# A change to a kernel

A Trainium2 kernel in raw Bass. Each change is traced through the code before it is run; then its result is given, and at the end why.

## The inputs

From the reference program:

~~~python
kernel_name = 'mk_lm_tower_d1_tok_ids512_r4_b3e938'
~~~

The reference program's inputs, by name, type and shape:

~~~text
x: int32 [32, 96]
L0_tok_emb: float32 [8000, 128]
L0_tok_Wq: float32 [128, 128]
L0_tok_bq: float32 [128]
L0_tok_Wk: float32 [128, 128]
L0_tok_bk: float32 [128]
L0_tok_Wv: float32 [128, 128]
L0_tok_bv: float32 [128]
L0_tok_attn_scale: float32 [128]
L0_tok_Wo: float32 [128, 128]
L0_tok_bo: float32 [128]
L0_tok_g1: float32 [128]
L0_tok_beta1: float32 [128]
L0_tok_W1: float32 [128, 512]
L0_tok_bf1: float32 [512]
L0_tok_W2: float32 [512, 128]
L0_tok_bf2: float32 [128]
L0_tok_g2: float32 [128]
L0_tok_beta2: float32 [128]
L0_attn_Wq: float32 [1024, 128]
L0_attn_Wk: float32 [1024, 128]
L0_attn_Wv: float32 [1024, 128]
L0_attn_Wo: float32 [128, 1024]
L0_ffn_ln1_g: float32 [128]
L0_ffn_ln1_b: float32 [128]
L0_ffn_Wr: float32 [128, 64]
L0_ffn_codebook: float32 [64, 64]
L0_ffn_W1: float32 [64, 128, 512]
L0_ffn_b1: float32 [64, 512]
L0_ffn_W2: float32 [64, 512, 128]
L0_ffn_b2: float32 [64, 128]
L0_ffn_Ws1: float32 [128, 256]
L0_ffn_bs1: float32 [256]
L0_ffn_Ws2: float32 [256, 128]
L0_ffn_bs2: float32 [128]
L0_ffn_ffln_g: float32 [128]
L0_ffn_ffln_b: float32 [128]
L0_ffn_Wf1: float32 [128, 512]
L0_ffn_bf1: float32 [512]
L0_ffn_Wf2: float32 [512, 128]
L0_ffn_bf2: float32 [128]
~~~

## The kernel

This version passes the check below. Parts that the changes do not touch are left out, as marked.

~~~python
from contextlib import ExitStack
import concourse.bass as bass
import numpy as np
from concourse import mybir
F32 = mybir.dt.float32
BF16 = mybir.dt.bfloat16
I32 = mybir.dt.int32
U32 = mybir.dt.uint32
ACT = mybir.ActivationFunctionType
ALU = mybir.AluOpType
AX = mybir.AxisListType
B, N, D = 32, 96, 128
G = 2
PAIRS = B // G
TN = G * N
T = B * N
VOCAB, DFF, H = 8000, 512, 8
FC = DFF // D
E, DR, TOPK, DSH = 64, 64, 2, 256
SC2 = DSH // D
TILE = 128
SLOTS = 16
ROWS_AHEAD = 8
# ... lines 24 to 26 left out
MOST = -(-((T * TOPK - E) // TILE + E - FIXED) // BLOCK)
MAXT = FIXED + MOST * BLOCK
# ... lines 29 to 31 left out
NT = T // TILE
NB = NT // G
NBT = G * TILE
RELAY = BLOCK + 1
PAGES = E * T // TILE
FILLS = PAIRS
FILLS_AHEAD = 4
HALF = T // FILLS // 2
DC = D + 1
# ... lines 41 to 61 left out
FIRST, PAST = -1, PAIRS + 6
SHARED_EARLY = 3
BIG_ORDER = [
# ... lines 65 to 69 left out
T_ORDER = [
    (2, "p1_turn"), (5, "tn_turn"), (3, "xa_turn"), (0, "xs_turn"), (2, "x1_turn"),
]
YA_ORDER = [
    (3, "ffn2"), (2, "attend1"), (5, "router"), (5, "logits"), (1, "v_rows"), (5, "ranks"),
# ... lines 75 to 83 left out
def at(n, k, stage, *which):
    if 0 <= n - k < PAIRS:
        stage(n - k, *which)
def at_end(n, k, stage, *which):
    if n - k == PAIRS - 1:
        stage(*which)
def numbered(order):
    found = {}
    for n in range(FIRST, PAST):
        for k, what in order:
            if 0 <= n - k < PAIRS and (n - k == PAIRS - 1 or not what.startswith("shared")):
                found[what, n - k] = len(found)
    return found
BIG_USE, T_USE, YA_USE = (numbered(order) for order in (BIG_ORDER, T_ORDER, YA_ORDER))
for j in range(SHARED_EARLY, NB - SHARED_LATE):
    BIG_USE[f"shared {j}", PAIRS - 1] = len(BIG_USE)
def program(nc, io, out):
    with ExitStack() as ctx:
# ... lines 102 to 105 left out
        rows_dram = nc.dram_tensor("rows_dram", ((PAGES + 1) * TILE, DC), F32).ap()
# ... lines 107 to 115 left out
        iota_e = sb("iota_e", [128, E])
# ... lines 117 to 136 left out
        cbT = sb("cbT", [DR, E])
# ... lines 138 to 157 left out
        res = sb("res", [128, PAIRS, G, D])
        xr = res[:, :, :, :].rearrange("p a g d -> p (a g d)")[:, 0:NT * D].rearrange("p (j n) -> p j n", j=NB)
        hall = sb("hall", [D, PAIRS, TN])
        gaps = sb("gaps", [N, PAIRS * G])
        gaps_t = sb("gaps_t", [128, NT])
# ... lines 163 to 165 left out
        rows_now = sb("rows_now", [N, G * TOPK, DC])
        slots = sb("slots", [N, PAIRS * G * TOPK], I32)
# ... lines 168 to 185 left out
        xaT = sb("xaT", [D, TN])
        gT = sb("gT", [D, H, TN])
        gT_cols = gT[:, :, :].rearrange("p h n -> p (h n)")
        eo = [gT_cols[:, r * D:(r + 1) * D] for r in range(ROWS_AHEAD)]
        vv_all = sb("vv", [128, G * H * D])
        vv = vv_all[0:N, :].rearrange("p (g d) -> p g d", g=G)
        pr_all = kept[:, 2 * H * D:].rearrange("p (a n) -> p a n", n=N)
        ysh = kept[:, 0:NT * D].rearrange("p (j n) -> p j n", j=NB)
        pr = pr_all[0:N, :, :]
        prT_all = sb("prT", [128, G * H * N])
        prT = prT_all[0:N, :].rearrange("p (a n) -> p a n", n=N)
        hrow = [prT_all[:, r * DC:(r + 1) * DC] for r in range(ROWS_AHEAD)]
        mx2 = sb("mx2", [N, G * H])
        es2 = sb("es2", [N, G * H])
        rs2 = sb("rs2", [N, G * H])
        tn = sb("tn", [N, G, D])
        rT = sb("rT", [DR, TN])
        top = sb("top", [N, G, 8])
        topi = sb("topi", [N, G, 8], U32)
        topf = sb("topf", [N, PAIRS * G * TOPK])
        oh = sb("oh", [N, G, TOPK, E])
        ohs = sb("ohs", [N, G, E])
        cums = sb("cums", [N, G, E])
        cum = cums[:, 0, :]
        rjunk = sb("rjunk", [N, G * TOPK, E])
        rank = sb("rank", [N, G * TOPK])
        slotf = sb("slotf", [N, PAIRS * G * TOPK])
        stat = {n: sb("stat_" + n, [N, G, 6]) for n in ("x1", "x2", "h0", "h1")}
        mv = {n: sb("mv_" + n, [N, G, 2]) for n in ("x1", "x2", "h0", "h1")}
        rstd = {n: sb("rstd_" + n, [N, G]) for n in ("x1", "x2", "h0")}
        ve = {n: sb("ve_" + n, [N, G]) for n in ("x1", "x2", "h0")}
        ve_h = sb("ve_h", [N, 3 * G])
        rstd_h = sb("rstd_h", [N, 3 * G])
        grow = sb("grow", [N, G])
        cntf = sb("cntf", [MAXT, E])
        cnti = sb("cnti", [MAXT, E], I32)
        ntf = sb("ntf", [MAXT, E])
        tend = sb("tend", [MAXT, E])
        le = sb("le", [MAXT, E])
        lejunk = sb("lejunk", [MAXT, E])
        tcol = sb("tcol", [MAXT, 8])
        ui = sb("ui", [MAXT, 1], I32)
        tinfo = sb("tinfo", [MAXT, 4])
        ttab = sb("ttab", [1, 2 * MAXT + 2], I32)
        toff = sb("toff", [TILE, ROWS_AHEAD], I32)
        hbT = sb("hbT", [D, 2, TILE])
        act_h = sb("act_h", [D, 2, DFF])
        zeros = act_h[:, :, :].rearrange("p a n -> p (a n)")
        ring = [arena[:, i * CW:(i + 1) * CW] for i in range(TRING)]
        er = arena[:, 0:NT * TOPK * D].rearrange("p (a j d) -> p a j d", a=NB, j=G * TOPK)
        sh = act_h[:, :, :].rearrange("p i (c n) -> p i c n", c=SC2)
        of = sb("of", [128, G, D])
        fh = vv_all[:, 4 * D:4 * D + FC * NBT].rearrange("p (c n) -> p c n", c=FC)
        rh = [vv_all[:, i * D:(i + 2) * D].rearrange("p (g d) -> p g d", g=G) for i in (2, 12, 14)]
        fT = prT_all[:, 10 * D:12 * D]
        hm1 = vv_all[:, 0:2 * D].rearrange("p (g d) -> p g d", g=G)
        fn = gT_cols[:, 8 * D:10 * D].rearrange("p (g d) -> p g d", g=G)
        fstat = sb("fstat", [128, G, 6])
        fmv = sb("fmv", [128, G, 2])
        fve = sb("fve", [128, G])
        frstd = sb("frstd", [128, G])
        b_s, b_qk, b_o, b_t, b_y = ps("b_s"), ps("b_qk"), ps("b_o"), ps("b_t"), ps("b_y")
        big = [ps("big0"), ps("big1"), ps("big2")]
        p_score = b_s[:, 0:SPLIT * N].rearrange("p (s n) -> p s n", s=SPLIT)
        p_q = b_qk[:, 0:TN]
        p_k = b_qk[:, TN:2 * TN]
        p_vp = b_y[0:N, 0:G * D].rearrange("p (g n) -> p g n", g=G)
        p_rT = b_y[0:DR, 0:TN]
        p_lg = b_y[0:N, 288:288 + G * E].rearrange("p (g e) -> p g e", g=G)
        p_att = b_y[0:N, 0:G * VC].rearrange("p (g n) -> p g n", g=G)
        p_y = b_y[0:N, 0:G * D].rearrange("p (g n) -> p g n", g=G)
        p_ranks = b_y[0:N, 320:320 + G * E]
        p_rank = p_ranks.rearrange("p (g n) -> p g n", g=G)
        p_o = b_o[0:N, 0:G * D].rearrange("p (g n) -> p g n", g=G)
        s = {n: ctx.enter_context(nc.semaphore("s_" + n)) for n in [
            "ids", "ld_a", "ld_b", "late", "consts", "gate", "pool_c", "setup_mm", "setup",
            "raw_mm", "raw_ev", "emb0", "emb1", "emb2", "xs", "kept", "xs_t", "qk", "queries", "add", "tanh", "score",
            "nmax", "exp1", "p1t", "vp", "att", "x1h", "x1_t", "x1T", "f", "y2",
            "h0_rows", "xa", "xa_t", "hg", "hv", "s2", "rs2", "pn",
            "nmax2", "halved", "t2", "o_init", "att2", "res", "tn", "tn_t", "r", "lg",
# ... lines 266 to 272 stand in the diff
            "fT", "f1", "fa", "f2", "of", "out"]}
        s_w = [s[f"w{i}"] for i in range(SLOTS)]
        s_h, s_st = ([s[f"{n}{r}"] for r in range(ROWS_AHEAD)] for n in ("h", "st"))
        s_big = [s["big0_ev"], s["big1_ev"], s["big2_ev"]]
        block = ctx.enter_context(nc.Block())
        def gate(eng, sem, value):
            eng.wait_ge(sem, value)
            eng.sem_inc(s["gate"], 1)
        def bank(p, what):
            return big[BIG_USE[what, p] % 3]
        def bank_free(p, what):
            use = BIG_USE[what, p]
            return s_big[use % 3], use // 3
        def big_read(p, what):
            use = BIG_USE[what, p]
            return s_big[use % 3], use // 3 + 1
        def shared_bank(j):
            return bank(PAIRS - 1, f"shared {j}") if j < NB - SHARED_LATE else big[j % 2]
# ... lines 291 to 296 stand in the diff
            return (t if known(t) else FIXED + t[1]) % size
        def uses(t, size):
            if known(t):
                return t // size + 1
            r = FIXED + t[1]
            return t[0] + len(range(r % size, FIXED, size)) + 1
        def later(t, n):
            return t + n if t + n < FIXED else (0, t + n - FIXED)
        def result_sem(j):
            return j if j < SINGLE else SINGLE + (j - SINGLE) // 2
        def next_tile(t):
            if known(t):
                return t + 1 if t + 1 < FIXED else (0, 0)
            return (t[0], t[1] + 1) if t[1] + 1 < BLOCK else (t[0] + 1, 0)
        def tile_less(t, n):
            if known(t):
                return t - n
            if t[1] >= n:
                return (t[0], t[1] - n)
            return (t[0] - 1, t[1] - n + BLOCK) if not known(t[0]) or t[0] > 0 else FIXED + t[1] - n
        def load_rows(eng, t):
            r = of_ring(t, ROWS_AHEAD)
            page = eng.value_load(ttab[0:1, bass.ds(number(t) + (MAXT + 2), 1)], min_val=0, max_val=PAGES)
            eng.dma_start(hrow[r], rows_dram.rearrange("(t p) c -> t p c", p=TILE)[bass.ds(page, 1), :, :]
                         .rearrange("a p c -> (a p) c")).then_inc(s_h[r], 16)
        def of_pair(t, p):
            return t[:, bass.ds(p * G * TOPK, G * TOPK)]
        def pair_of(t, p):
            return t[0:N, bass.ds(p, 1), :, :].rearrange("p a g d -> p (a g) d")
        @block.sync
        def _(sp):
            def load(dst, src, sem):
                sp.dma_start(dst, src).then_inc(sem, 16)
            load(tok_i[:, :], io["x"], s["ids"])
            load(ident[:, :], io["ident"], s["ld_a"])
            load(pe_rows[:, :], io["pe"], s["ld_a"])
            load(wqk[:, 0, :], io["L0_tok_Wq"], s["ld_a"])
            load(wqk[:, 1, :], io["L0_tok_Wk"], s["ld_a"])
            load(cols[:, :], io["cols"], s["ld_a"])
            sp.wait_ge(s["emb0"], 16 * G)
            load(wvT[:, :], io["tok_WvT"], s["ld_b"])
            load(wo[:, :], io["L0_tok_Wo"], s["ld_b"])
            for n in ROWS:
                load(rows[n][:, :], io["row_" + n].partition_broadcast(128), s["ld_b"])
            for i, n in enumerate(["Wq", "Wk", "Wv", "WoT"]):
                load(raw[:, i, :].rearrange("p (h d) -> p h d", h=H),
                     io["attn_" + n].rearrange("(h k) d -> k h d", h=H), s["late"])
            load(w1[:, :], io["L0_tok_W1"], s["late"])
            load(w2[:, :, :], io["L0_tok_W2"].rearrange("(c p) n -> p c n", p=D), s["late"])
            load(mask[:, :], io["mask"], s["late"])
            load(wr[:, :], io["L0_ffn_Wr"], s["late"])
            load(cbT[:, :], io["cbT"], s["late"])
            load(tri[:, :], io["tri"], s["late"])
            load(shift_eye[:, :], io["shift_eye"], s["late"])
            load(ws1[:, :], io["L0_ffn_Ws1"], s["late"])
            load(ws2[:, :, :], io["L0_ffn_Ws2"].rearrange("(c p) n -> p c n", p=D), s["late"])
# ... lines 353 to 380 stand in the diff
                slot = of_ring(t, SLOTS)
                e = sp.value_load(ttab[0:1, bass.ds(number(t), 1)], min_val=0, max_val=E - 1)
                sp.dma_start(wslot[:, slot, :], io["wpack"][bass.ds(e, 1), :, :]).then_inc(s_w[slot], 16)
            def next_expert(t):
                if known(t):
                    sp.wait_ge(s["eo"], t + 1)
                else:
                    gate(sp, s["eo"], number(t) + 1)
                load_expert(later(t, SLOTS) if known(t) else (t[0] + 1, t[1]))
            for t in range(ROWS_FIRST):
                load_expert(t)
            sp.wait_ge(s["scat"], 16 * TOPK * B)
            load_rows(sp, 0)
            for t in range(1, ROWS_AHEAD):
                load_rows(sp, t)
                load_expert(t + ROWS_FIRST - 1)
            for t in range(ROWS_AHEAD + ROWS_FIRST - 1, SLOTS):
                load_expert(t)
            for t in range(FIXED):
                if t == BLOCK:
                    sp.wait_ge(s["x_st"], 16 * PAIRS)
                    load(xr.rearrange("p j (g d) -> p (j g) d", g=G), x_dram.rearrange("(q r) d -> r q d", r=TILE),
                         s["x_back"])
                if t + SLOTS < FIXED + BLOCK:
                    next_expert(t)
            blocks = blocks_less(sp, 0)
            with sp.Fori(0, blocks - 1) as v:
                for r in range(BLOCK):
                    next_expert((v, r))
            for r in range(ROWS_AHEAD):
                gate(sp, s_st[of_ring((0, r), ROWS_AHEAD)], (blocks + (uses((0, r), ROWS_AHEAD) - 1)) * 16)
            def load_results(first, past):
                load(er[:, first:past, :, :].rearrange("p a (g k) d -> p (a g) (k d)", k=TOPK),
                     eo_dram.rearrange("(q r k) d -> r q (k d)", r=TILE, k=TOPK)[:, first * G:past * G, :],
                     s[f"er{result_sem(first)}"])
            for j in range(SINGLE):
                load_results(j, j + 1)
            for j in range(SINGLE, NB, 2):
                load_results(j, j + 2)
            def store_out(p):
                gate(sp, s["of"], p + 1)
                sp.dma_start(out.rearrange("b n d -> (b n) d")[bass.ds(p * NBT, NBT), :]
                             .rearrange("(g r) d -> r g d", g=G), of[:, :, :]).then_inc(s["out"], 16)
            store_out(0)
            with sp.Fori(1, NB) as p:
                store_out(p)
            sp.wait_ge(s["out"], 16 * NB)
        @block.gpsimd
        def _(pool):
            pool.memset(apad[:, :], 0.0).then_inc(s["pool_c"], 1)
            pool.memset(vrow[:, :, :], 1.0).then_inc(s["pool_c"], 1)
            pool.memset(ones[:, :], 1.0).then_inc(s["pool_c"], 1)
            pool.memset(halves[:, 0:2 * G], -0.5).then_inc(s["pool_c"], 1)
            def gather_rows(dst, index, sem):
                pool.indirect_dma_start(
                    dst, None, io["L0_tok_emb"], bass.IndirectOffsetOnAxis(ap=index.bitcast(U32), axis=0),
                    bounds_check=VOCAB - 1, oob_is_err=False).then_inc(sem, 16)
            pool.wait_ge(s["ids"], 17)
            for p in range(EARLY):
                for g in range(G):
                    b = p * G + g
                    gather_rows(res[0:N, p, g, :], eidx[:, b:b + 1], s[f"emb{p}"])
            pool.memset(halves[:, 2 * G:], 0.5)
            pool.memset(base_e[:, :], float(np.exp(1.0 / TEMP)))
            pool.memset(fhalf[:, :], -0.5).then_inc(s["pool_c"], 1)
            pool.memset(cum, 0.0).then_inc(s["pool_c"], 1)
            pool.iota(choice[:, :], [[TOPK * N, B], [1, TOPK]], base=-NO_ID, channel_multiplier=TOPK,
                      allow_small_or_imprecise_dtypes=True).then_inc(s["pool_c"], 1)
            pool.iota(iota_e[:, :], [[1, E]], base=0, channel_multiplier=0,
                      allow_small_or_imprecise_dtypes=True).then_inc(s["pool_c"], 1)
            pool.iota(iota_t[:, :], [[1, 1]], base=0, channel_multiplier=1,
                      allow_small_or_imprecise_dtypes=True).then_inc(s["pool_c"], 1)
            pool.memset(zeros, 0.0).then_inc(s["zeros"], 1)
            def setup(p):
                if p:
                    return
                pool.wait_ge(s["late"], 16 * 15)
                pool.tensor_copy(ident_h[:, :], ident[0:N, 0:N])
                pool.tensor_copy(mask_h[:, :], mask[:, :]).then_inc(s["halved"], 1)
            def keep_x(p):
                if p == 0:
                    pool.wait_ge(s["setup"], 1)
                pool.wait_ge(s["xs"], p + 1)
                pool.tensor_tensor(pair_of(res, p), xs[:, :, :], v_bias[:, :].unsqueeze(1).to_broadcast([N, G, D]),
                                   ALU.add).then_inc(s["kept"], 1)
            def gather_emb(p, g):
                if p < EARLY:
                    return
                if g == 0:
                    wait(pool, s["xs"], p if p > EARLY else 0)
                b = p * G + g
                gather_rows(emb[:, g, :], eidx[:, b:b + 1], s["emb2"])
            def root(p, n):
                pool.wait_ge(s["var_" + n], p + 1)
                pool.tensor_tensor(rstd[n][:, :], ve[n][:, :], halves[:, 0:G], ALU.pow)\
                    .then_inc(s["rstd_" + n], 1)
            def roots_h1(p):
                pool.wait_ge(s["var_h1"], p + 1)
                pool.tensor_tensor(rstd_h[:, :], ve_h[:, :], halves[:, :], ALU.pow).then_inc(s["rstd_h1"], 1)
            def normalise(p, k):
                pool.wait_ge(s["rs2"], 4 * p + k + 1)
                v = pr[:, 4 * k:4 * k + 4, :]
                pool.tensor_tensor(v, v, rs2[:, 4 * k:4 * k + 4].unsqueeze(2).to_broadcast([N, 4, N]),
                                   ALU.mult).then_inc(s["pn"], 1)
            def residual(p):
                pool.wait_ge(s["tn"], p + 1)
                for g in range(G):
                    last = pool.tensor_scalar(pair_of(res, p)[:, g, :], tn[:, g, :], grow[:, g:g + 1],
                                              mv["h1"][:, g, 0:1], ALU.mult, ALU.add)
                last.then_inc(s["res"], 1)
            def cum_pair(p):
                pool.wait_ge(s["rank_ps"], p + 1)
                pool.tensor_tensor(cums[:, 0, :], cums[:, 1, :], ohs[:, 1, :], ALU.add).then_inc(s["cum"], 1)
            def both_hot(p):
                wait(pool, s["cum"], p)
                pool.wait_ge(s["hot"], p + 1)
                pool.tensor_tensor(ohs[:, :, :], oh[:, :, 0, :], oh[:, :, 1, :], ALU.add).then_inc(s["ohs"], 1)
            def counted(p):
                pool.wait_ge(s["ohs"], p + 1)
                pool.tensor_tensor(cums[:, 1, :], cums[:, 0, :], ohs[:, 0, :], ALU.add).then_inc(s["oh"], 1)
            def keep_rows(p):
                wait(pool, s["scat"], p * 16 * G * TOPK)
                pool.wait_ge(s["tn"], p + 1)
                pool.tensor_copy(rows_now[:, :, 0:D].rearrange("p (g k) d -> p g k d", g=G),
                                 tn[:, :, :].unsqueeze(2).to_broadcast([N, G, TOPK, D]))
                pool.tensor_copy(rows_now[:, :, D], of_pair(choice, p)).then_inc(s["tid"], 1)
# ... lines 507 to 513 stand in the diff
                    at_col = p * G * TOPK + j
                    pool.indirect_dma_start(
                        rows_dram, bass.IndirectOffsetOnAxis(ap=slots[:, at_col:at_col + 1].bitcast(U32), axis=0),
                        rows_now[:, j, :], None, bounds_check=E * T - 1,
                        oob_is_err=False).then_inc(s["scat"], 16)
            def body(n):
                at(n, 0, keep_x)
                at(n, -1, gather_emb, 0)
                at(n, 4, normalise, 3)
                at(n, 2, root, "x1")
                at(n, 5, both_hot)
                at(n, 5, counted)
                at(n, -1, gather_emb, 1)
                at(n, 5, keep_rows)
                at(n, 3, normalise, 0)
                at(n, 4, roots_h1)
                at(n, 5, scatter_rows, 0)
                at(n, 5, cum_pair)
                at(n, 4, residual)
                at(n, 2, setup)
                at(n, 2, root, "x2")
                at(n, 3, normalise, 1)
                at(n, 2, root, "h0")
                at(n, 3, normalise, 2)
                at(n, 5, scatter_rows, 1)
            in_turns(body)
            def store_rows(t):
                if known(t):
                    pool.wait_ge(s["eo"], t + 1)
                else:
                    gate(pool, s["eo"], number(t) + 1)
                r = of_ring(t, ROWS_AHEAD)
                pool.indirect_dma_start(
                    eo_dram, bass.IndirectOffsetOnAxis(ap=toff[:, r:r + 1].bitcast(U32), axis=0),
                    eo[r], None, bounds_check=TOPK * T - 1, oob_is_err=False).then_inc(s_st[r], 16)
            def weigh():
                pool.wait_ge(s["gaps_t"], 1)
                pool.tensor_tensor(gap_e[:, :], base_e[:, :], gaps_t[:, :], ALU.pow).then_inc(s["gap_e"], 1)
            for t in range(FIXED):
                store_rows(t)
                if t == RELAY + 3:
                    weigh()
            blocks = blocks_less(pool, 0)
            with pool.Fori(0, blocks) as v:
                for r in range(BLOCK):
                    store_rows((v, r))
            def rstd_last(j):
                pool.wait_ge(s["fve"], j + 1)
                pool.tensor_tensor(frstd[:, :], fve[:, :], fhalf[:, :], ALU.pow).then_inc(s["frstd"], 1)
            for j in range(NB):
                rstd_last(j)
        @block.scalar
        def _(act):
            act.preload_act_table(ACT.Exp)
            def tanh(p, c):
                act.wait_ge(s["add"], p * CH + c + 1)
                v = ring[c % TRING]
                act.activation(v, v, ACT.Tanh).then_inc(s["tanh"], 1)
            def xT_copy(p):
                wait(act, s["qk"], p)
                wait(act, s["vp"], p)
                act.wait_ge(s["xs_t"], p + 1)
                act.activation(xT[:, :], b_t[:, 0:TN], ACT.Identity).then_inc(s["t_ev"], 1)
            def exp1(p):
                wait(act, s["p1t"], p)
                act.wait_ge(s["nmax"], p + 1)
                for x in range(SPLIT):
                    last = act.activation(p1[:, x, :], p_score[:, x, :], ACT.Exp, bias=nmax[:, x:x + 1])
                last.then_inc(s["exp1"], 1)
            def x1T_affine(p):
                wait(act, s["y2"], p)
                act.wait_ge(s["x1_t"], p + 1)
                act.activation(x1T[:, :], b_t[:, 0:TN], ACT.Identity, bias=beta1, scale=g1).then_inc(s["x1T"], 1)
                act.activation(x1bT[:, :], b_t[:, 0:TN], ACT.Identity, bias=b1f2[:, :], scale=g1)\
                    .then_inc(s["t_ev"], 1)
            def relu(p, k):
                wait(act, s["y2"], p)
                act.wait_ge(s["f"], 2 * p + k + 1)
                for j in range(2):
                    c = 2 * k + j
                    last = act.activation(hid[:, c, :], bank(p, f"ffn1 {k}")[:, j * TN:(j + 1) * TN], ACT.Relu,
                                          bias=bf1[:, c:c + 1])
                last.then_inc(big_read(p, f"ffn1 {k}")[0], 1)
            def products(p):
                if p:
                    return
                for i in range(4):
                    act.wait_ge(s["raw_mm"], i + 1)
                    act.activation((mh if i < 2 else vo)[:, (i % 2) * 512:(i % 2 + 1) * 512],
                                   [big[0], big[1], big[2], b_o][i][:, :], ACT.Identity,
                                   scale=-SCALE if i < 2 else 1.0).then_inc(s["raw_ev"], 1)
            def xaT_copy(p):
                wait(act, s["hv"], 4 * p)
                wait(act, s["s2"], 4 * p)
                act.wait_ge(s["xa_t"], p + 1)
                act.activation(xaT[:, :], b_t[:, 0:TN], ACT.Identity).then_inc(s["t_ev"], 1)
            def g_copy(p, k):
                wait(act, s["s2"], 4 * p - 1 + k // 2)
                act.wait_ge(s["hg"], 4 * p + k + 1)
                act.activation(gT[:, 2 * k:2 * k + 2, :].rearrange("p a n -> p (a n)"),
                               bank(p, f"heads_g {k}")[:, 0:2 * TN], ACT.Identity)\
                    .then_inc(big_read(p, f"heads_g {k}")[0], 1)
            def vv_copy(p, k):
                wait(act, s["att2"], 4 * p - 3 + k)
                act.wait_ge(s["hv"], 4 * p + k + 1)
                act.activation(vv[:, k // 2, (k % 2) * 512:(k % 2 + 1) * 512],
                               bank(p, f"heads_v {k}")[0:N, :], ACT.Identity)\
                    .then_inc(big_read(p, f"heads_v {k}")[0], 1)
            def exp2(p, k):
                wait(act, s["t2"], 4 * p - 3 + k)
                act.wait_ge(s["nmax2"], 4 * p + k + 1)
                for j in range(4):
                    h = 4 * k + j
                    last = act.activation(pr[:, h, :], bank(p, f"scores {k}")[0:N, j * N:(j + 1) * N], ACT.Exp,
                                          bias=mx2[:, h:h + 1], scale=-1.0, accum_out=es2[:, h:h + 1])
                last.then_inc(big_read(p, f"scores {k}")[0], 1)
            def prT_copy(p, k):
                wait(act, s["att2"], 4 * p - 3 + k)
                act.wait_ge(s["t2"], 4 * p + k + 1)
                act.activation(prT[:, 4 * k:4 * k + 4, :].rearrange("p a n -> p (a n)"),
                               bank(p, f"pr_turn {k}")[0:N, 0:4 * N], ACT.Identity)\
                    .then_inc(big_read(p, f"pr_turn {k}")[0], 1)
            def hT_affine(p):
                act.wait_ge(s["tn_t"], p + 1)
                act.activation(hall[:, p, :], b_t[:, 0:TN],
                               ACT.Identity, bias=ln1_b, scale=ln1_g).then_inc(s["t_ev"], 1)
            def v_copy(p):
                wait(act, s["att"], p)
                act.wait_ge(s["vp"], p + 1)
                act.activation(vrow[:, :, 0:D], p_vp, ACT.Identity).then_inc(s["ya_ev"], 1)
            def rT_copy(p):
                wait(act, s["lg"], p)
                act.wait_ge(s["r"], p + 1)
# ... lines 647 to 653 stand in the diff
                act.wait_ge(s["sh_ps"], j + 1)
                for c in range(SC2):
                    last = act.activation(sh[:, j % 2, c, :], shared_bank(j)[:, c * NBT:(c + 1) * NBT], ACT.Silu,
                                          bias=bs1[:, c:c + 1])
                last.then_inc(big_read(PAIRS - 1, f"shared {j}")[0] if j < NB - SHARED_LATE else s["sh"], 1)
            def body(n):
                at(n, 1, tanh, 1)
                at(n, 4, vv_copy, 1)
                at(n, 1, tanh, 2)
                at(n, 4, exp2, 1)
                at(n, 4, vv_copy, 2)
                at(n, 1, tanh, 3)
                at(n, 5, hT_affine)
                at(n, 4, exp2, 2)
                at(n, 4, vv_copy, 3)
                at(n, 5, rT_copy)
                at(n, 4, exp2, 3)
                at(n, 3, xaT_copy)
                at(n, 4, prT_copy, 0)
                at(n, 4, prT_copy, 1)
                at(n, 1, tanh, 4)
                at(n, 3, g_copy, 0)
                at(n, 3, g_copy, 1)
                at(n, 4, prT_copy, 2)
                at(n, 1, tanh, 5)
                at(n, 2, products)
                at_end(n, 5, silu_shared, 0)
                at(n, 0, xT_copy)
                at(n, 3, g_copy, 2)
                at_end(n, 6, silu_shared, 1)
                at(n, 1, tanh, 6)
                at(n, 1, tanh, 7)
                at(n, 4, prT_copy, 3)
                at(n, 3, exp2, 0)
                at(n, 2, x1T_affine)
                at(n, 3, g_copy, 3)
                at(n, 0, tanh, 0)
                at(n, 1, v_copy)
                at(n, 3, vv_copy, 0)
                at(n, 1, exp1)
                at(n, 2, relu, 0)
                at(n, 2, relu, 1)
            act.wait_ge(s["ld_a"], 16 * 5)
            in_turns(body)
            def next_rows(t):
                if known(t):
                    act.wait_ge(s["toff"], t + 1)
                else:
                    gate(act, s["toff"], number(t) + 1)
                load_rows(act, later(t, ROWS_AHEAD) if known(t) else (t[0] + 1, t[1]))
            for j in range(2, NB - SHARED_LATE):
                silu_shared(j)
            def silu(t):
                act.wait_ge(s["g1"], number(t) + 1)
                i, slot = of_ring(t, 2), of_ring(t, SLOTS)
                for c in range(FC):
                    last = act.activation(act_h[:, i, c * TILE:(c + 1) * TILE],
                                          big[i][:, c * TILE:(c + 1) * TILE], ACT.Silu,
                                          bias=wslot[:, slot, 2 * DFF + c:2 * DFF + c + 1])
                last.then_inc(s["silu"], 1)
            for t in range(FIXED):
                silu(t)
                next_rows(t)
            blocks = blocks_less(act, 0)
            with act.Fori(0, blocks - 1) as v:
                for r in range(BLOCK):
                    silu((v, r))
                    next_rows((v, r))
            last = blocks_less(act, 1)
            for r in range(BLOCK):
                silu((last, r))
            for j in range(NB - SHARED_LATE, NB):
                silu_shared(j)
            def silu_last(j):
                for c in range(FC):
                    if c % 2 == 0:
                        act.wait_ge(s["f1"], 2 * j + c // 2 + 1)
                    act.activation(fh[:, c, :], big[c // 2][:, (c % 2) * NBT:(c % 2 + 1) * NBT],
                                   ACT.Silu, bias=fbf1[:, c:c + 1]).then_inc(s["fa"], 1)
            def f_affine(j):
# ... lines 734 to 741 left out
            with act.Fori(2, NB) as j:
# ... lines 743 to 745 left out
        def _(dve):
# ... lines 747 to 777 left out
            def add(p, c):
# ... lines 779 to 784 left out
                dve.tensor_tensor(
                    ring[c % TRING].rearrange("p (x m n) -> p x m n", m=CQ, n=N),
                    qv.unsqueeze(3).to_broadcast([D, SPLIT * QG, CQ, N]),
                    kv.unsqueeze(1).unsqueeze(1).to_broadcast([D, SPLIT * QG, CQ, N]), ALU.add)\
                    .then_inc(s["add"], 1)
            def x_rows(p):
# ... lines 791 to 796 left out
                dve.scalar_tensor_tensor(xs[:, :, :], pair_of(res, p) if p < EARLY else emb[:, :, :],
                                         float(np.float32(D) ** np.float32(0.5)),
                                         pe_rows[:, :].unsqueeze(1).to_broadcast([N, G, D]),
# ... lines 800 to 823 left out
            def means(p, n):
                if n == "h1":
                    wait(dve, s["res"], p)
# ... lines 827 to 831 left out
            def variance(p, n):
# ... lines 833 to 836 left out
                else:
                    dve.tensor_scalar(ve_h[:, 0:G], mv[n][:, :, 1], EPS, None, ALU.add)
                    dve.tensor_scalar(ve_h[:, G:3 * G].rearrange("p (a g) -> p a g", g=G),
                                      mv[n][:, :, 1].unsqueeze(1).to_broadcast([N, 2, G]),
# ... lines 841 to 846 left out
            def x1_rows(p):
                dve.wait_ge(s["kept"], p + 1)
                ch.wait_for("rsum")
                for g in range(G):
                    last = dve.scalar_tensor_tensor(x1[:, g, :], p_att[:, g, 0:D], rsum[:, g:g + 1],
                                                    pair_of(res, p)[:, g, :], ALU.mult, ALU.add)
                last.then_inc(s["ya_ev"], 1)
            def x1_stats(p):
                dve.wait_ge(s["ya_ev"], YA_USE["attend1", p] + 1)
# ... lines 856 to 866 left out
            def x2_rows(p):
# ... lines 868 to 871 left out
                last.then_inc(s["ya_ev"], 1)
            def x2_norm(p):
                wait(dve, s["o_init"], p)
                dve.wait_ge(s["ya_ev"], YA_USE["ffn2", p] + 1)
# ... lines 876 to 910 left out
            def route(p):
# ... lines 912 to 918 left out
                last.then_inc(s["ya_ev"], 1)
                dve.tensor_tensor(gaps[:, p * G:(p + 1) * G], top[:, :, 1], top[:, :, 0], ALU.subtract)
            def chosen(p):
                dve.wait_ge(s["ya_ev"], YA_USE["logits", p] + 1)
                ch.link(dve.tensor_copy(of_pair(topf, p).rearrange("p (g k) -> p g k", g=G), topi[:, :, 0:TOPK]))
                ch.mark("topf")
            def one_hot(p):
                ch.wait_for("topf")
                dve.tensor_tensor(
                    oh[:, :, :, :].rearrange("p g k e -> p (g k) e"),
                    iota_e[0:N, :].unsqueeze(1).to_broadcast([N, G * TOPK, E]),
                    of_pair(topf, p).unsqueeze(2).to_broadcast([N, G * TOPK, E]), ALU.is_equal)\
                    .then_inc(s["hot"], 1)
            def ranks(p):
# ... lines 933 to 938 left out
                last.then_inc(s["ya_ev"], 1)
                dve.wait_ge(s["ya_ev"], YA_USE["ranks", p] + 1)
# ... lines 941 to 944 left out
            def shared_rows(j):
                dve.wait_ge(s["ys"], j + 1)
                dve.scalar_tensor_tensor(ysh[:, j, :].rearrange("p (g d) -> p g d", g=G),
                                         [b_s, b_qk][j % 2][:, 0:NBT].rearrange("p (g d) -> p g d", g=G), SHARED,
                                         bs2q[:, :].unsqueeze(1).to_broadcast([128, G, D]), ALU.mult, ALU.add)\
                    .then_inc(s["ysh"], 1)
# ... lines 951 to 998 left out
            dve.wait_ge(s["cnt"], 1)
            ch.link(dve.tensor_scalar(cnti[:, :], b_t[0:MAXT, 0:E], float(TILE - 1), None, ALU.add))
# ... lines 1001 to 1014 left out
            ch.link(dve.tensor_scalar(tinfo[:, 0:1], tcol[:, 0:1], float(E - 1), None, ALU.min))
            ch.link(dve.tensor_tensor(tcol[:, 2:3], iota_t[0:MAXT, 0:1], tcol[:, 1:2], ALU.subtract))
            ch.link(dve.tensor_scalar(tcol[:, 4:5], tend[:, E - 1:E], float(-FIXED), None, ALU.add))
            ch.link(dve.tensor_scalar(ui[:, :], tend[:, E - 1:E], float(BLOCK - 1 - FIXED), 1.0 / BLOCK,
# ... lines 1019 to 1023 left out
            dve.tensor_scalar(tinfo[:, 3:4], tcol[:, 3:4], float(PAGES), None, ALU.min)
# ... lines 1025 to 1033 left out
            for n in range(2):
                last = dve.tensor_scalar(tinfo[:, 1 + n:2 + n], tcol[:, 6:7], float(LEAST), float(n),
                                         ALU.max, ALU.subtract)
            last.then_inc(s["tinfo"], 1)
            dve.wait_ge(s["trow"], 1)
            dve.tensor_copy(ttab[0:1, :], b_y[0:1, 0:2 * MAXT + 2]).then_inc(s["ttab"], 1)
            dve.wait_ge(s["ttab"], 1)
            for j in range(2, NB - SHARED_LATE):
                shared_rows(j)
            def hb_affine(t):
# ... lines 1044 to 1049 left out
                dve.tensor_scalar(toff[:, r:r + 1], hrow[r][:, D:DC], float(NO_ID), None, ALU.add)\
                    .then_inc(s["toff"], 1)
# ... lines 1052 to 1056 left out
            def take_relaid():
                dve.wait_ge(s["relaid"], 1)
                dve.tensor_copy(gaps_t[:, :].rearrange("p (m a) -> p a m", a=TILES3),
                                b_y[:, NT * TOPK:NT * (TOPK + 1)].rearrange("p (a m) -> p a m", a=TILES3))\
                    .then_inc(s["gaps_t"], 1)
            def weights(i):
                if i == 0:
                    dve.wait_ge(s["gap_e"], 1)
                    ch.link(dve.tensor_scalar(gaps_t[:, :], gap_e[:, :], 1.0, None, ALU.add))
                elif i == 1:
                    ch.wait()
                    ch.link(dve.reciprocal(wts[:, :, 0], gaps_t[:, :]))
# ... lines 1069 to 1071 left out
            def add_fbf2(i):
                if i == 0:
                    dve.wait_ge(s["x_back"], 16)
                for j in range(3 * i, 3 * i + 3):
                    v = xr[:, j, :].rearrange("p (g d) -> p g d", g=G)
                    dve.tensor_tensor(v, v, rows["fbf2"][:, :].unsqueeze(1).to_broadcast([128, G, D]), ALU.add)
# ... lines 1078 to 1091 left out
            with dve.Fori(1, blocks) as v:
# ... lines 1093 to 1100 left out
            def mixture(j):
                dve.wait_ge(s[f"er{result_sem(j)}"], 16)
                for k, (src, dst) in enumerate([(ysh[:, j, :].rearrange("p (g d) -> p g d", g=G), hm1), (hm1, hm)]):
# ... lines 1104 to 1144 left out
        def _(pe):
# ... lines 1146 to 1186 left out
            def v_rows(p):
                if p == 0:
                    pe.wait_ge(s["setup"], 1)
                wait(pe, s["ya_ev"], YA_USE["v_rows", p])
# ... lines 1191 to 1194 left out
            def products(p):
# ... lines 1196 to 1198 left out
                pe.wait_ge(s["late"], 16 * 15)
# ... lines 1200 to 1213 left out
            def attend1(p):
                wait(pe, s["ya_ev"], YA_USE["attend1", p])
                pe.wait_ge(s["ya_ev"], YA_USE["v_rows", p] + 1)
# ... lines 1217 to 1234 left out
            def ffn2(p):
                wait(pe, s["ya_ev"], YA_USE["ffn2", p])
# ... lines 1237 to 1265 left out
            def scores(p, k):
# ... lines 1267 to 1269 left out
                pe.matmul(dst[0:N, 0:4 * N], ident_h[:, :], mask_h[:, :].unsqueeze(1).to_broadcast([N, 4, N]),
# ... lines 1271 to 1302 left out
            def router(p):
                wait(pe, s["ya_ev"], YA_USE["router", p])
                pe.wait_ge(s["t_ev"], T_USE["tn_turn", p] + 1)
                pe.matmul(p_rT, wr[:, :], hall[:, p, :], start=True, stop=True).then_inc(s["r"], 1)
            def logits(p):
                wait(pe, s["ya_ev"], YA_USE["logits", p])
                pe.wait_ge(s["ya_ev"], YA_USE["router", p] + 1)
# ... lines 1310 to 1312 left out
            def ranks(p):
                wait(pe, s["ya_ev"], YA_USE["ranks", p])
# ... lines 1315 to 1319 left out
            def shared1(j):
                if j < NB - SHARED_LATE:
                    pe.wait_ge(*bank_free(PAIRS - 1, f"shared {j}"))
                elif j >= NB - SHARED_LATE + 2:
# ... lines 1324 to 1328 left out
            def shared2(j):
                if j == 0:
                    pe.wait_ge(s["exp1"], PAIRS)
                elif j == 1:
                    pe.wait_ge(s["add"], CH * PAIRS)
                else:
                    pe.wait_ge(s["ysh"], j - 1)
                if j < NB - SHARED_LATE:
                    pe.wait_ge(*big_read(PAIRS - 1, f"shared {j}"))
# ... lines 1338 to 1345 left out
            def body(n):
# ... lines 1347 to 1361 left out
                at(n, 2, attend1)
# ... lines 1363 to 1398 left out
            pe.wait_ge(s["cum"], PAIRS)
            pe.wait_ge(s["slot"], PAIRS)
            pe.matmul(b_t[0:MAXT, 0:E], ones[:, 0:MAXT], cum, start=True, stop=True).then_inc(s["cnt"], 1)
# ... lines 1402 to 1404 left out
            pe.wait_ge(s["tinfo"], 1)
            for c, at_col in ((0, 0), (3, MAXT + 2)):
                pe.matmul(b_y[0:1, at_col:at_col + MAXT], tinfo[:, c:c + 1], ident[0:MAXT, 0:MAXT],
                          start=True, stop=True)
            for i in range(2):
                last = pe.matmul(b_y[0:1, MAXT + i:MAXT + i + 1], tinfo[:, 1 + i:2 + i],
                                 ident[0:MAXT, 0:1], start=True, stop=True)
            last.then_inc(s["trow"], 1)
# ... lines 1413 to 1416 left out
            def relay():
                pe.wait_ge(s["slot"], PAIRS)
# ... lines 1419 to 1425 left out
                last.then_inc(s["relaid"], 1)
# ... lines 1427 to 1459 left out
            for j in range(NB - SHARED_LATE - 3, NB - SHARED_LATE):
                pe.wait_ge(*big_read(PAIRS - 1, f"shared {j}"))
            pe.wait_ge(s["ysh"], NB - SHARED_LATE)
# ... lines 1463 to 1471 left out
            with pe.Fori(1, blocks - 1) as v:
# ... lines 1473 to 1490 left out
            def last2(j):
                if known(j) and j == 0:
                    pe.wait_ge(s["ysh"], NB)
# ... lines 1494 to 1502 left out
            pe.sem_inc(s["gate"], 1)
# ... lines 1504 to 1514 left out
            with pe.Fori(2, NB) as j:
# ... lines 1516 to 1518 left out
def _inputs(inputs):
# ... lines 1520 to 1538 left out
    w2 = f["L0_ffn_W2"].reshape(E, FC, D, D).transpose(0, 2, 1, 3).reshape(E, D, DFF)
    b1 = f["L0_ffn_b1"].reshape(E, FC, D).transpose(0, 2, 1)
    b2 = np.broadcast_to(f["L0_ffn_b2"][:, None, :], (E, D, D))
# ... lines 1542 to 1564 left out
~~~

## The check

Each version is built for the chip and then run in the instruction-level simulator with its race detector on. The run must end, and the outputs must be finite and agree with the reference within bounds. A version can fail by a data race, a semaphore race, a deadlock, NaN or inf, wrong values, a read of memory that it has not written, or a refusal by the build. The simulator fills memory that was never written with NaN and refuses most reads of bytes that still belong to an earlier tile.

## Change 1, to the kernel above

~~~diff
--- before.py
+++ after.py
@@ -266,7 +266,7 @@
             "hot", "ohs", "cum", "oh", "rank_ps", "slot", "tid", "scat", "gap_e", "chain",
             "big0_ev", "big1_ev", "big2_ev", "t_ev", "ya_ev",
             *[f"{m}_{n}" for m in ("var", "rstd") for n in ("x1", "x2", "h0", "h1")],
-            "x_st", "relaid", "gaps_t", "ysh", "cnt", "tinfo", "trow", "ttab", "zeros", "filled", "x_back", "toff",
+            "x_st", "relaid", "gaps_t", "ysh", "cnt", "tinfo", "trow", "ttab", "zeros", "filled", "filled1", "x_back", "toff",
             *[f"w{i}" for i in range(SLOTS)], *[f"{n}{r}" for n in ("h", "st") for r in range(ROWS_AHEAD)],
             "tr", "hbT", "g1", "silu", "g2", "eo",
             *[f"er{i}" for i in range(RESULT_SEMS)], "sh_ps", "sh", "ys", "fve", "frstd", "fn", "fT_ps",
@@ -291,6 +291,8 @@
         def blocks_less(eng, n):
             at = MAXT + n
             return eng.value_load(ttab[0:1, at:at + 1], min_val=LEAST - n, max_val=MOST - n)
+        def fill_done(f):
+            return (s["filled1"], 32 * (f // 2 + 1)) if f % 2 else (s["filled"], 16 + 32 * (f // 2 + 1))
         def number(t):
             return t if known(t) else t[0] * BLOCK + (FIXED + t[1])
         def of_ring(t, size):
@@ -353,28 +355,30 @@
             load(wf1[:, :], io["L0_ffn_Wf1"], s["late"])
             load(wf2[:, :, :], io["L0_ffn_Wf2"].rearrange("(c p) n -> p c n", p=D), s["late"])
             sp.wait_ge(s["zeros"], 1)
-            def fill(f, before=None):
-                if before is not None:
-                    gate(sp, s["filled"], before)
+            def fill(f):
+                if f == 1:
+                    sp.wait_ge(s["filled"], 16)
+                elif f >= 2:
+                    sp.wait_ge(*fill_done(f - 2))
                 parts = rows_dram[0:PAGES * TILE, :].rearrange("(e q r) c -> q e (r c)", e=E, r=HALF)
                 for h in range(2):
                     sp.dma_start(
                         parts[bass.ds(f * 2 + h, 1), :, :].rearrange("q e (a n) -> (q e) a n", a=FILLS),
                         zeros[h * E:(h + 1) * E, 0:HALF * DC // FILLS].unsqueeze(1)
-                        .to_broadcast([E, FILLS, HALF * DC // FILLS])).then_inc(s["filled"], 16)
+                        .to_broadcast([E, FILLS, HALF * DC // FILLS])).then_inc(fill_done(f)[0], 16)
             def store_x(p):
-                gate(sp, s["res"], p + 1)
+                sp.wait_ge(s["res"], p + 1)
                 sp.dma_start(x_dram[bass.ds(p * TN, TN), :].rearrange("(g n) d -> n g d", g=G),
                              pair_of(res, p)).then_inc(s["x_st"], 16)
-            sp.wait_ge(s["ya_ev"], YA_USE["attend1", 0] + 1)
+            sp.wait_ge(s["late"], 16 * 15)
             sp.dma_start(rows_dram[PAGES * TILE:, :], zeros[:, 0:DC]).then_inc(s["filled"], 16)
             for f in range(FILLS_AHEAD):
-                fill(f, 32 * f + 16)
+                fill(f)
             store_x(0)
-            with sp.Fori(1, FILLS - FILLS_AHEAD + 1) as p:
+            for p in range(1, FILLS - FILLS_AHEAD + 1):
                 store_x(p)
-                fill(p + (FILLS_AHEAD - 1), 32 * (p + (FILLS_AHEAD - 1)) + 16)
-            with sp.Fori(FILLS - FILLS_AHEAD + 1, PAIRS) as p:
+                fill(p + (FILLS_AHEAD - 1))
+            for p in range(FILLS - FILLS_AHEAD + 1, PAIRS):
                 store_x(p)
             sp.wait_ge(s["ttab"], 1)
             def load_expert(t):
@@ -507,7 +511,9 @@
             def scatter_rows(p, g):
                 if g == 0:
                     pool.wait_ge(s["tid"], p + 1)
-                    pool.wait_ge(s["filled"], 32 * p + 48)
+                    if p:
+                        pool.wait_ge(*fill_done(p - 1))
+                    pool.wait_ge(*fill_done(p))
                     pool.wait_ge(s["slot"], p + 1)
                 for k in range(TOPK):
                     j = g * TOPK + k
@@ -647,7 +653,8 @@
                 act.activation(rT[:, :], p_rT, ACT.Identity).then_inc(s["ya_ev"], 1)
             def silu_shared(j):
                 if j == 0:
-                    act.wait_ge(s["filled"], 16 + 32 * FILLS)
+                    act.wait_ge(*fill_done(FILLS - 2))
+                    act.wait_ge(*fill_done(FILLS - 1))
                     act.preload_act_table(ACT.Silu)
                 if j >= 2:
                     act.wait_ge(s["ys"], j - 1)
~~~

### Trace

1. Hunks in order.
 - Semaphore list: a new name "filled1".
 - `fill_done(f)`: odd f gives ("filled1", 32*(f//2+1)); even f gives ("filled", 16+32*(f//2+1)).
 - sync block, `fill`: the `before` gate goes. f==1 waits on "filled" 16, f>=2 waits on `fill_done(f-2)`, and the DMAs increment `fill_done(f)[0]`.
 - sync block, `store_x`: plain wait instead of `gate`.
 - sync block, start of the fills: waits for "late" 240 instead of an attend1 count of "ya_ev".
 - sync block, loops: two `Fori` become Python loops.
 - gpsimd, `scatter_rows`: waits on `fill_done(p-1)` and `fill_done(p)`.
 - scalar, `silu_shared(0)`: waits on `fill_done(14)` and `fill_done(15)`.

2. Constants. B=32 and G=2 give PAIRS=16, so FILLS=16 and FILLS_AHEAD=4. T=3072, so HALF=3072//16//2=96. The first loop issues fills 0..3. `range(1, 13)` issues `fill(p + 3)`, which is fills 4..15. `range(13, 16)` stores pairs 13..15, after pairs 0..12 are stored earlier. Every fill and every store is issued once, as the dynamic loops did.

3. The "late" wait. Is 16*15 the total? The printed loads on "late" are four raw weights, then w1, w2, mask, wr, cbT, tri, shift_eye, ws1, ws2, and then wf1 and wf2. That is 4+9+2=15, all issued by the sync engine before this wait. The threshold equals everything issued, so it has only one meaning. No circular wait arises, because these are plain loads issued earlier.

4. "filled" from the start, by hand. `sp.dma_start(rows_dram[PAGES * TILE:, :], zeros[:, 0:DC]).then_inc(s["filled"], 16)` issues the padding page. `fill(0)` takes neither branch of `if f == 1 ... elif f >= 2`, so the engine goes straight on. Its two DMAs carry `.then_inc(fill_done(f)[0], 16)`, and `fill_done(0)` is ("filled", 48). Three DMAs with 48 increments on one semaphore are now in flight.

5. `fill(1)` then does `sp.wait_ge(s["filled"], 16)`. Which increments meet 16? Before the change, `fill(0, 16)` waited for 16 before its own DMAs went out, so only the padding DMA could supply it. Now fill 0's two DMAs are already issued. The 16 may come from the padding DMA, from either half of fill 0, or from a mixture of partial counts. The Trainium skill's DMA page says completion is not FIFO per issuing engine. It warns that when DMAs in flight share a semaphore, a lower threshold can pass on another DMA's increments, and that only the full total means the data landed. No line between the padding DMA and `fill(1)` orders fill 0's increments after this wait. Nor does one wait for all 48. So 32 increments are unordered with a wait at 16. This is a semaphore race.

6. Does anything make the order harmless to a checker? The padding page and fill 0 write disjoint parts of rows_dram (`PAGES * TILE:` against `0:PAGES * TILE`), so no memory access is at stake. `fill(1)` writes another slice of `parts`, f*2+h = 2 and 3, so it needs no earlier data. The values would therefore stay right, but the wait itself remains ambiguous. The sync queue issues these in program order, which says nothing about completion. The finding stands.

7. The later waits. `fill(2)` waits on "filled" 48, and issued on it by then are 16+32=48, the whole total. `fill(3)` waits on "filled1" 32, and only fill 1 has been issued there. `fill(4)` waits on "filled" 80, with 48+32 issued. `fill(9)` waits on `fill_done(7)`, "filled1" 128, with fills 1, 3, 5, 7 issued, 4*32=128. `fill(15)` waits on `fill_done(13)`, "filled1" 224, with seven odd fills issued. Each of these thresholds equals the issued total, and the next increments are issued only after the sync engine has seen it. These are unambiguous, unlike the one in step 5.

8. `scatter_rows`. p=0 waits on "filled" 48, which covers the padding and fill 0. p=1 waits on 48 and then "filled1" 32. p=8 waits on `fill_done(7)` = 128 on "filled1" and `fill_done(8)` = 16+160=176 on "filled". Fill f covers rows 192f to 192f+191 of each expert, and pair p adds at most 192 rows to one expert, so fills 0..p suffice. Same-parity thresholds are cumulative, so p and p-1 cover all earlier fills. Could fill p+2 raise the semaphore early? It is issued only after the sync engine saw `fill_done(p)`, so the count at that threshold comes from the right DMAs.

9. `silu_shared(0)` writes `sh`, a view of `act_h`, as is `zeros`, which the fills read. The final totals are 16+32*8=272 on "filled" and 256 on "filled1", exactly `fill_done(14)` and `fill_done(15)`. Every read of zeros has ended before that write.

10. Deadlock and `store_x`. `fill(4)` follows `store_x(1)`, which needs "res" 2. Scatter p needs fill p, and fills 0..3 go out before any store. Scatter 4 follows fill 4, which needs residual 1. In body order, residual at offset 4 runs for pair 1 in turn 5, while scatter 4 runs in turn 9. No cycle forms. "res" has one in-order producer, the gpsimd engine. The removed `gate` drops increments of "gate"; no printed line waits on that semaphore. Semaphore numbers: one more name; the list is partly unseen in use, but the printed names stay under the 256 on the core, of which some are reserved.

11. Weighing. The layout of the fills, the scatters and the reuse of `act_h` are ordered. The single fault is `fill(1)`'s wait for 16 on a semaphore that already has three DMAs in flight, present on every schedule since the issue order is fixed. No data depends on it, so the values would stay right; the race report comes for the ambiguous wait itself. The forecast is a semaphore race.

Verdict before the run: it fails with a semaphore race (chance of passing: 14 in 100).

### Result

The version failed with a semaphore race.

~~~text
SemaphoreRace: SP (I-87) waits for semaphore $182 s_filled >= 16, which can be met by SP (I-83) (incremented it to 16) and also by SP (I-85) (incremented it to 48): on hardware the wait may pass after either.
~~~

## Trying a fix

Step 5 found it: SP (I-87) is fill(1)'s wait for s_filled >= 16. SP (I-83) is the padding DMA, reaching 16; SP (I-85) belongs to fill(0), reaching 48. The 16 must be awaited before fill(0)'s DMAs; fill(1) uses "filled1" and needs no wait.

~~~diff
--- before.py
+++ after.py
@@ -357,5 +357,5 @@
             sp.wait_ge(s["zeros"], 1)
             def fill(f):
-                if f == 1:
+                if f == 0:
                     sp.wait_ge(s["filled"], 16)
                 elif f >= 2:
~~~

At the wait for 16 only the padding DMA has been issued on "filled". Fill 0 then brings it to 48, and fill 2 waits for 48; fill 1 alone brings "filled1" to 32, and fill 3 waits for that. Two fills still overlap and no total changes. The remaining risk is a second report from the plain "res" wait or an unprinted user of "gate", which looks small. Chance of passing: 88 in 100.

The patched version passed the check.

The run confirms that the report is gone in the simulator; the patched version was not run on a chip. The patch adds more order than needed and gives up the overlap of the padding store with `fill(0)`. "The 16 must be awaited" is too strong: without that wait, 48 is still the whole count that `fill(2)` awaits, and no fill needs the padding page. That smaller patch was not run.

## Why change 1 failed

The rule is in the message and on the Trainium skill's DMA page: completion is not FIFO per issuing engine, and with DMAs in flight on one semaphore a partial threshold proves nothing about one of them.

In the passing kernel `fill(0, 16)` gated on 16 before its own DMAs.

Passing early would spoil no data, and every later wait on "filled" asks for at least the full 48. By the code, only the checker objects here; a chip was not run.

The trace in hindsight. The forecast was right. Step 5 decided it, on the facts of step 4, and both hold. The result settles step 6's question: disjoint destinations do not excuse the ambiguous wait. The repair's pass, not the failing run, bears out the waits of steps 7, 8 and 9, and only in the simulator, since the patched version keeps them. The claim in step 10 about "gate" and the semaphore count rests partly on left-out lines, though the patched version met no fault there.

To carry over. When a chain of DMAs is split over two semaphores, recount for each wait how much has already been issued on that semaphore. A wait below that total is ambiguous even if no data depends on it, unless the further increments were issued only after its threshold had been seen, as with the waits of `scatter_rows`. The first links, where an extra store shares the count, need tracing by hand.
